# A change to a kernel

A Trainium2 kernel in raw Bass. Each change is traced through the code before it is run; then its result is given, and at the end why.

## The inputs

From the reference program:

~~~python
kernel_name = 'mk_flamingo_gated_d4_seqx_r8_15da02'
~~~

The reference program's inputs, by name, type and shape:

~~~text
x: float32 [4, 256, 256]
ctx_512: float32 [4, 256, 64]
g_xattn: float32 [4]
g_ffn: float32 [4]
L0_xattn_W_k: float32 [64, 64]
L0_xattn_b_k: float32 [64]
L0_xattn_ln_gamma: float32 [256]
L0_xattn_ln_beta: float32 [256]
L0_ffn_router_w: float32 [256, 64]
L0_ffn_router_bias: float32 [64]
L0_ffn_wg: float32 [64, 256, 64]
L0_ffn_wu: float32 [64, 256, 64]
L0_ffn_wd: float32 [64, 64, 256]
L0_ffn_swg: float32 [2, 256, 256]
L0_ffn_swu: float32 [2, 256, 256]
L0_ffn_swd: float32 [2, 256, 256]
L1_ffn_ln1_w: float32 [256]
L1_ffn_ln2_w: float32 [256]
L1_ffn_Wq: float32 [256, 256]
L1_ffn_Wk: float32 [256, 256]
L1_ffn_Wv: float32 [256, 256]
L1_ffn_Wo: float32 [256, 256]
L1_ffn_A: float32 [256, 16]
L1_ffn_B: float32 [16, 1024]
L1_ffn_W_in_base: float32 [1024, 256]
L1_ffn_W_up_base: float32 [1024, 256]
L1_ffn_W_down: float32 [256, 1024]
L2_xattn_W: float32 [1, 128]
L2_xattn_b: float32 [1]
L2_ffn_w1: float32 [1024, 256]
L2_ffn_b1: float32 [1024]
L2_ffn_ln_g: float32 [1024]
L2_ffn_ln_b: float32 [1024]
L2_ffn_w2: float32 [256, 1024]
L2_ffn_b2: float32 [256]
L3_xattn_Wc: float32 [256, 256]
L3_xattn_bc: float32 [256]
L3_ffn_gamma: float32 [256]
L3_ffn_beta: float32 [256]
L3_ffn_mu: float32 [256, 16, 128]
L3_ffn_scale: float32 [1]
L3_ffn_W1: float32 [16, 256, 64]
L3_ffn_b1: float32 [16, 64]
L3_ffn_W2: float32 [16, 64, 256]
L3_ffn_b2: float32 [16, 256]
~~~

## The kernel

This version passes the check below. Parts that the changes do not touch are left out, as marked.

~~~python
from collections import namedtuple
from contextlib import ExitStack
import numpy as np
import concourse.bass as bass
from concourse import mybir
P = 128
ALU = mybir.AluOpType
ACT = mybir.ActivationFunctionType
F32 = mybir.dt.float32
FR = mybir.dt.float32r
BF16 = mybir.dt.bfloat16
I32 = mybir.dt.int32
AX = mybir.AxisListType.X
B, N, D = 4, 256, 256
NT = N // P
DC = D // P
CD = 64
E, F = 64, 64
TOPK = 4
# ... lines 20 to 23 left out
SLOTS = SE * SS
MASKED = -1e30
BIG = 3e38
ROUND = 1.5 * 2.0 ** 23
TOKENS = B * N
T0 = 2 * NT
HALVES = TOKENS // 512
# ... lines 31 to 75 left out
def bank_uses(stream):
# ... lines 77 to 97 left out
    return {key: n for n, (_, _, _, key) in enumerate(sorted(at))}
USES = {stream: bank_uses(stream) for stream in GROUPS}
def maxima_landed(stream, s):
# ... lines 101 to 107 stand in the diff
     "mu_parts", "mu_partsT_ps", "mu_partsT", "mu_spread", "mu_normed", "l3f_xl", "l3f_rs", "l3f_xT_ps", "l3f_xT",
     "logits_ps", "logits_out", "logits_max", "row_parts", "row_partsT_ps", "row_partsT", "row_max_all", "row_max_read",
# ... lines 110 to 128 left out
class Steps:
    def __init__(self, eng, sem):
        self.eng, self.sem, self.n = eng, sem, 0
    def __call__(self, *instructions):
        for ins in instructions:
            ins.then_inc(self.sem, 1)
        self.n += len(instructions)
        self.eng.wait_ge(self.sem, self.n)
def flamingo(nc, I, out):
    with ExitStack() as ctx:
        sems, batch_sems = {}, []
        def once(name):
            if name in STAGES[2]:
                return S(name)
            if name not in sems:
                sems[name] = ctx.enter_context(nc.semaphore(name))
            return sems[name]
        def S(name):
            for names in STAGES:
                if name in names:
                    name = f"of_stage{names.index(name)}"
            if name not in sems:
                sems[name] = ctx.enter_context(nc.semaphore(name))
                batch_sems.append(sems[name])
            return sems[name]
        top = [(nc.sbuf_base + 63) // 64 * 64]
        high = [0]
        def sb(name, shape, dt=F32):
            size = int(np.prod(shape[1:])) * (2 if dt == BF16 else 4)
            t = nc.alloc_sbuf_tensor_at(name, list(shape), dt, offset=top[0])
            top[0] += (size + 31) // 32 * 32
            high[0] = max(high[0], top[0])
            return t
        bank = [ctx.enter_context(nc.psum_tensor(f"bank{k}", [P, 512], F32)) for k in range(8)]
        bankb = [k[:, :].bitcast(BF16) for k in bank]
        xs = sb("xs", [P, B * NT, D])
        ctxs = sb("ctxs", [P, B * NT, CD])
        ident = sb("ident", [P, P])
# ... lines 167 to 171 left out
        gates = sb("gates", [P, 8])
        mst = sb("mst", [P, NT, 3, 32], BF16)
        wkT = sb("wkT", [CD, CD])
        bk_col = sb("bk_col", [CD, 1])
# ... lines 176 to 183 left out
        early = top[0]
# ... lines 185 to 190 left out
        rowsD = {n: sb("row_" + n, [P, D]) for n in
# ... lines 192 to 197 left out
        bn = sb("bn", [P, 2 * T0, 6])
        mv = sb("mv", [P, T0, 2])
        ve = sb("ve", [P, T0])
        vex = sb("vex", [P, 2 * T0])
        rs = sb("rs", [P, 4])
        nw = sb("nw", [P, 4])
        st = sb("st", [P, 16])
# ... lines 205 to 215 left out
        xh = sb("xh", [P, DC, TOKENS], FR)
        comb = sb("comb", [P, TOKENS], FR)
        picks = sb("picks", [P, E // 2, P], BF16)
        pick = [sb(f"pick{k}", [P, P], FR) for k in range(2)]
        SLOTN = 4
# ... lines 221 to 227 left out
        hu = [sb(f"hu{k}", [P, 512]) for k in range(2)]
# ... lines 229 to 247 stand in the diff
        xlo = sb("xlo", [P, DC, TOKENS], FR)
        wh = [sb(f"wh{k}", [P, 3, D], FR) for k in range(2)]
        wl = [sb(f"wl{k}", [P, 3, D], FR) for k in range(2)]
# ... lines 251 to 262 stand in the diff
            l2_raw.append(sb(f"l2_raw{k}", [P, 2048]))
        top[0] = region
        top[0] += DC * TOKENS * 4
        stage = [sb(f"stage{k}", [P, 2048]) for k in range(4)]
        wo = sb("wo", [P, DC, D])
        after_prep = max(top[0], after_experts + 8192)
        top[0] = region
        tern = [sb(f"tern{k}", [P, 2048], BF16) for k in range(2)]
        top[0] = early
# ... lines 272 to 275 left out
        top[0] = region
# ... lines 277 to 280 left out
        top[0] = region
# ... lines 282 to 290 left out
        tmp = sb("tmp", [P, NT, D])
# ... lines 292 to 294 left out
        xT = sb("xT", [P, DC, N])
        qkf = sb("qkf", [P, 2, NT, 512])
        top[0] = max(top[0], after_prep)
# ... lines 298 to 302 left out
        xn = sb("xn", [P, 2, NT, D])
# ... lines 304 to 310 left out
        top[0] = after_late
# ... lines 312 to 328 left out
        top[0] = after_late
        sig1 = sb("sig1", [P, T0, D])
        assert top[0] <= after_operands
        top[0] = after_hT
# ... lines 333 to 337 left out
        top[0] = after_c
# ... lines 339 to 346 left out
        top[0] = at_q2
        xn2 = [sb("xn20", [P, T0, D])]
        top[0] = after_operands
        xn2.append(sb("xn21", [P, T0, D]))
        top[0] = at_q2T
        sig = [sb("sig0", [P, T0, D]), sig1]
        cT8 = sb("cT8", [CD, TOKENS])
        top[0] = after_c
        q1 = sb("q1", [P, T0, D], BF16)
        top[0] = after_c
        mu2 = sb("mu2", [P, DC, SLOTS])
        atT = sb("atT", [P, DC, TOKENS])
        top[0] = after_c
        lg = [sb(f"lg{k}", [P, NT, SLOTS]) for k in range(2)]
# ... lines 361 to 364 left out
        top[0] = after_mu
# ... lines 366 to 368 left out
        top[0] = after_late
# ... lines 370 to 409 left out
        PREP = []
# ... lines 411 to 417 left out
        PREP += blocks_of(stage[3], D, F1, lambda ic, o, n: wdT[:, ic, o:o + n])
# ... lines 419 to 426 stand in the diff
                    eng.sem_clear(range(first, a + 1))
                    first = b
        def end_of_batch(eng):
            eng.sem_inc(once("batch_arrived"), 1)
        @block.sync
        def _(sp):
            W = sp.dma_start
            ld = once("first_loads")
            W(xs[:, :, :], I["x"].rearrange("b (i p) d -> p (b i) d", p=P)).then_inc(once("x_loaded"), 16)
            W(ctxs[:, :, :], I["ctx_512"].rearrange("b (i p) d -> p (b i) d", p=P)).then_inc(once("x_loaded"), 16)
            W(wkT[:, :], I["L0_xattn_W_k"]).then_inc(ld, 16)
            W(bk_col[:, :], I["L0_xattn_b_k"].rearrange("(p a) -> p a", a=1)).then_inc(ld, 16)
            W(bk_row[:, :], I["L0_xattn_b_k"].partition_broadcast(P)).then_inc(ld, 16)
            for n in ("L0_xattn_ln_gamma", "L0_xattn_ln_beta"):
                W(rowsD[n][:, :], I[n].partition_broadcast(P)).then_inc(ld, 16)
            W(gates[:, 0:4], I["g_xattn"].partition_broadcast(P)).then_inc(ld, 16)
            W(gates[:, 4:8], I["g_ffn"].partition_broadcast(P)).then_inc(ld, 16)
            W(rw[:, :, :], I["L0_ffn_router_w"].rearrange("(p c) e -> p c e", c=DC)).then_inc(ld, 16)
            W(rb[:, :], I["L0_ffn_router_bias"].partition_broadcast(P)).then_inc(ld, 16)
            def load_experts(k, pair, shared):
                sem = once(f"experts_loaded{k}")
                for w, name in ((wg[k], "g"), (wu[k], "u")):
                    for e in range(2):
                        if shared is None:
                            src = I["L0_ffn_w" + name].rearrange("(q e) (p c) f -> e q p c f", e=2, c=DC)[e, pair]
                        else:
                            src = I["L0_ffn_sw" + name].rearrange("s (p c) (q e f) -> s q e p c f", c=DC, e=2, f=F)[
# ... lines 454 to 499 left out
            def maxima_to_rows(stream, s):
                t, (L, _, _) = ROOM[stream], GROUPS[stream][s]
                r, _, _ = of_use(stream, ("m", s))
                sp.wait_ge(S(f"left{r % 2}"), r // 2 + 1)
                if L == "l1x":
                    for e in range(2):
                        W(t.qT[64 * e + 48:64 * e + 51, s % 4, 0:4, :], t.mT[12 * e:12 * e + 12, s % 2, :])\
# ... lines 507 to 513 stand in the diff
            sp.wait_ge(S("scores"), tiles_before("A", None))
            W(mun[:, :, :], I["L3_ffn_mu"].rearrange("(c p) e s -> p c (e s)", p=P)).then_inc(once("mu_loaded"), 16)
# ... lines 516 to 522 stand in the diff
            for f in range(2):
                W(w2p[f * SH:(f + 1) * SH, :, :], I["L3_ffn_W2"].rearrange("(q f) h d -> f h q d", f=2)[f]).then_inc(late, 16)
            sp.wait_ge(once("b2s_cleared"), 1)
# ... lines 526 to 528 left out
            sp.sem_inc(once("went_on"), 1)
            for s in range(len(GROUPS["C"])):
                maxima_to_rows("C", s)
            for b in range(B):
                sp.wait_ge(once("x_final"), b * NT + NT)
                sp.sem_inc(once("went_on"), 1)
                W(out.rearrange("b (i p) d -> b p i d", p=P)[b], xs[:, NT * b:NT * b + NT, :]).then_inc(once("x_out"), 16)
            sp.wait_ge(once("x_out"), B * 16)
        def four_transposes(pe, dst, src, ident_, strided=False):
# ... lines 538 to 543 left out
        def _(pe):
# ... lines 545 to 547 left out
            pe.transpose(bank[0][0:CD, 0:CD], wkT[:, :], ident[0:CD, 0:CD]).then_inc(once("wk_turned"), 1)
            pe.wait_ge(once("wkT_ready"), 1)
# ... lines 550 to 605 stand in the diff
                    for j, (w, v) in enumerate(((wh, xh), (wh, xlo), (wl, xh))):
# ... lines 607 to 628 left out
            for h in range(HALVES):
                for m in range(DC):
# ... lines 631 to 636 stand in the diff
                        u = 2 * k + h
                        if u + 1 < 2 * SLOTN:
                            up((u + 1) // 2, (u + 1) % 2, t * 8 + (u + 1), t * SLOTN + (u + 1) // 2)
                        else:
                            up(0, 0, t * 8 + 8, t * SLOTN + SLOTN)
                        down(k, h, t * 8 + u, t * SLOTN + k)
            T = E // 2 // SLOTN
            for u in range(2 * SLOTN):
# ... lines 645 to 650 stand in the diff
                    for m in range(DC):
                        last = pe.transpose(bank[4 + k][:, i * D + m * P:i * D + (m + 1) * P],
                                            yT[:, m, (2 * k + i) * P:(2 * k + i + 1) * P], ident[:, :])
# ... lines 654 to 656 left out
            mm(bank[4][:, 0:2], ones[:, :], st[:, 0:2], start=True, stop=True).then_inc(once("abs_total"), 1)
# ... lines 658 to 799 left out
            def attention(stream):
# ... lines 801 to 812 left out
                def turn_queries(s, m):
# ... lines 814 to 817 left out
                    if L == "l1x":
                        src = t.qst[:, s % 2, :].rearrange("p (i h d) -> p i h d", i=NT, d=64)
# ... lines 820 to 823 left out
                    else:
                        src = t.qst[:, s % 2, 0:NT * 8 * 48].rearrange("p (i h d) -> p i h d", i=NT, d=48)
# ... lines 826 to 831 left out
                def turn_keys(s, m):
# ... lines 833 to 836 left out
                    for j in range(4):
                        for i in range(NT):
# ... lines 839 to 841 left out
                            else:
                                src = kstc if L == "l3x" else kstf[:, s % 2, :].rearrange("p (i h d) -> p i h d", i=NT, d=48)
# ... lines 844 to 1076 left out
                for r in (used[0] - 1, used[0]):
                    pe.wait_ge(S(f"left{r % 2}"), r // 2 + 1)
# ... lines 1079 to 1085 stand in the diff
                        last = pe.transpose(bank[2 * h + cc][:, i * P:(i + 1) * P],
                                            at_f[:, 2 * h + i // NT, i % NT, cc * P:(cc + 1) * P], ident[:, :])
                    last.then_inc(S("atT_ps"), 1)
            for h in range(HALVES):
# ... lines 1090 to 1264 left out
        def _(act):
            def copy(dst, src, scale=1.0):
                return act.activation(dst, src, ACT.Copy, scale=scale)
            act.wait_ge(once("first_loads"), 9 * 16)
            act.activation(gates[:, :], gates[:, :], ACT.Tanh).then_inc(once("gates_ready"), 1)
# ... lines 1270 to 1301 stand in the diff
                act.wait_ge(once("up_used"), u + 1)
                act.activation(sg[k % 2][:, :], bank[4 + n % 4][:, :], ACT.Silu).then_inc(once("gate_used"), 1)
                act.wait_ge(once("hidden_full"), u + 1)
                copy(hhi[k % 2][:, :], hh[k % 2][:, :]).then_inc(once("hidden_high"), 1)
            act.wait_ge(once("picks"), 2)
# ... lines 1307 to 1312 stand in the diff
                    copy(yT[:, m, h * 512:(h + 1) * 512], bank[2 * m + h][:, :]).then_inc(once("experts_out"), 1)
            act.wait_ge(once("l2_loaded"), 2 * 16)
            for k, scratch in enumerate((w1qT, w2qT)):
                act.activation(scratch[:, :, :].rearrange("p c f -> p (c f)"), l2_raw[k][:, :], ACT.Abs, accum_out=st[:, k:k + 1]).then_inc(once("abs_sums"), 1)
            for g, (srcs, dst) in enumerate(PREP + PREPB):
# ... lines 1318 to 1320 left out
                src = (bank if g < len(PREP) else bankb)[g % 4]
                copy(dst, src[:, 0:len(srcs) * P], scale=0.25 if g < DC else 1.0).then_inc(once("prep_done"), 1)
            def x_turned(b):
                act.wait_ge(S("l3f_xT_ps"), b + 1)
                copy(xT3[b % 2][:, :, :], bank[0][:, :].rearrange("p (c t) -> p c t", c=DC)).then_inc(S("l3f_xT"), 1)
# ... lines 1326 to 1360 left out
            def attention(stream):
# ... lines 1362 to 1366 left out
                def norm(b):
                    if b >= 2:
                        act.wait_ge(S("q_parts"), LAST[groups[0][0], b - 2] + 1)
                    for i in range(NT):
                        n = NT * b + i
                        last = act.activation(t.xn[:, b % 2, i, :], xs[:, n, :], ACT.Identity, bias=nmx[:, n:n + 1],
                                              scale=rsx[:, n:n + 1])
# ... lines 1374 to 1462 left out
                                row_maxima_turned(0)
# ... lines 1464 to 1470 stand in the diff
                    copy(atT[:, cc, h * 512:(h + 1) * 512], bank[2 * h + cc][:, :]).then_inc(S("atT"), 1)
            for h in range(HALVES):
                act.wait_ge(S("mod_ps"), h + 1)
                act.activation(modT[:, h * 512:(h + 1) * 512], bank[6 + h][0:R, :], ACT.Tanh).then_inc(S("modT"), 1)
            for h in range(HALVES):
                act.wait_ge(S("c_turned"), h + 1)
                copy(cT8[:, h * 512:(h + 1) * 512], bank[6 + h][0:CD, :]).then_inc(S("cT2"), 1)
            act.wait_ge(S("si"), 1)
            for h in range(HALVES):
                act.wait_ge(S("sj_ps"), h + 1)
                for i in range(T0):
                    act.activation(sig[h][:, i, :], bank[4 + h][:, i // NT * N:(i // NT + 1) * N], ACT.Sigmoid,
                                   bias=l2v[:, T0 * h + i:T0 * h + i + 1]).then_inc(S("l2_sig"), 1)
# ... lines 1484 to 1489 left out
            def l2_normed(h):
                act.wait_ge(S("l2_norm"), h + 1)
                for i in range(T0):
                    act.activation(xn2[h][:, i, :], l2_rows_of(h, i), ACT.Identity, bias=l2v[:, 12 + i:13 + i],
                                   scale=l2v[:, 8 + i:9 + i]).then_inc(S("l2_xn"), 1)
# ... lines 1495 to 1582 left out
        def _(dve):
            V = nc.vector
            ts, tt, stt = V.tensor_scalar, V.tensor_tensor, V.scalar_tensor_tensor
# ... lines 1586 to 1596 left out
            def rsqrt(step, out_, v):
                rsqrt_seed(step, out_, v)
                for _ in range(3):
                    rsqrt_turn(step, out_, v)
            def stats(step, src, *scales, between=None, tiles=NT):
                step(*[V.bn_stats(bn[:, i, :], src(i)) for i in range(tiles)])
                step(*[V.bn_aggr(mv[:, i, :], bn[:, i, :]) for i in range(tiles)])
                step(*[ts(ve[:, tiles * k:tiles * k + tiles], mv[:, 0:tiles, 1], m, a, ALU.mult, ALU.add)
                       for k, (m, a) in enumerate(scales)], *(between() if between else []))
                rsqrt(step, rs[:, 0:tiles * len(scales)], ve[:, 0:tiles * len(scales)])
            def x_rows(i):
                return x3[:, i, :]
            def less_mean_times(out_, src, w, tiles=NT):
                return [stt(out=out_(i), in0=src(i), scalar=mv[:, i, 0:1], in1=w, op0=ALU.subtract, op1=ALU.mult)
                        for i in range(tiles)]
# ... lines 1612 to 1623 left out
            step = step_once = Steps(dve, once("dve_step_prep"))
            dve.wait_ge(once("consts"), 1)
            heads = st[0:96, 0:16]
            step(V.reduce_sum(heads, ident[0:96, 0:96].rearrange("p (s h) -> p h s", h=32)[:, 0:16, :], AX))
            step(V.tensor_copy(sel[:, :, :], heads.unsqueeze(2).broadcast_to([96, 16, P])))
            dve.sem_inc(once("sel_ready"), 1)
# ... lines 1630 to 1683 stand in the diff
            dve.sem_inc(once("up_used"), 2)
            dve.wait_ge(once("rest_loads"), REST * 16)
            def rest_of_hidden(k, u):
                dve.wait_ge(once("hidden_high"), u + 1)
                tt(hlo[k % 2][:, :], hh[k % 2][:, :], hhi[k % 2][:, :].bitcast(F32), ALU.subtract)\
                    .then_inc(once("hidden_made"), 1)
            with dve.Fori(0, E // 2 // SLOTN) as t:
                for k in range(2 * SLOTN):
# ... lines 1692 to 1694 left out
                    tt(hu[k % 2][:, :], bank[4 + (n + 1) % 4][:, :], sg[k % 2][:, :], ALU.mult).then_inc(once("up_used"), 1)
# ... lines 1696 to 1698 left out
                    tt(hh[k % 2][:, :], bank[4 + (n + 2) % 4][:, :], hu[k % 2][:, :], ALU.mult).then_inc(once("hidden_full"), 1)
                    rest_of_hidden(k, u)
            for k in range(2 * SLOTN):
                n, u = 3 * k, E + k
# ... lines 1703 to 1705 left out
                tt(hh[k % 2][:, :], bank[4 + (n + 1) % 4][:, :], sg[k % 2][:, :], ALU.mult).then_inc(once("up_used"), 1)
# ... lines 1707 to 1712 stand in the diff
                stt(out=rows, in0=bank[4 + k][:, :].rearrange("p (i d) -> p i d", i=2), scalar=gates[:, 4:5], in1=rows,
                    op0=ALU.mult, op1=ALU.add).then_inc(once("xs_updated"), 1)
            dve.wait_ge(once("abs_total"), 1)
            step(ts(wdq[:, :], bank[4][:, 0:2], 1.0 / (F1 * D), 1e-5, ALU.mult, ALU.max))
            step(V.reciprocal(st[:, 2:4], wdq[:, :]))
            for k in range(2):
# ... lines 1719 to 1721 left out
                ts(tern[k][:, :], w, ROUND, None, ALU.subtract).then_inc(once("ternary"), 1)
# ... lines 1723 to 1729 left out
            def norm_tokens(step, p):
                rows, tiles = xs[:, T0 * p:T0 * p + T0, :], range(T0)
# ... lines 1732 to 1795 left out
            def attention(step, stream):
# ... lines 1797 to 1856 left out
                def between(b, n):
# ... lines 1858 to 1957 left out
                                row_max_read(step, 0)
# ... lines 1959 to 1965 stand in the diff
                   for i in range(2 * T0)])
            step(ts(l2v[:, 0:8], l2v[:, 0:8], l2b[:, 0:1], None, ALU.add), V.memset(l2v[:, 56:57], -ROUND),
                 ts(rowsD["L2_ffn_b2"][:, :], rowsD["L2_ffn_b2"][:, :], gates[:, 6:7], None, ALU.mult))
            dve.sem_inc(S("si"), 1)
            dve.sem_inc(S("l2_bias_row"), 1)
            for h in range(HALVES):
# ... lines 1972 to 1975 left out
            def hidden(h, f):
                n = 8 * h + f
                dve.wait_ge(S("ffn_silu"), n + 1)
                tt(gu[:, h, f, :], bank[2 * (n % 2) + 1][:, :], sgf[n % 2][:, :], ALU.mult).then_inc(S("ffn_gu"), 1)
# ... lines 1980 to 1997 left out
            tiles = range(T0)
# ... lines 1999 to 2157 left out
        def _(pool):
# ... lines 2159 to 2178 left out
            step(G.memset(picks[:, :, :], 0.0))
# ... lines 2180 to 2200 stand in the diff
                for m, cols in enumerate((slice(0, 2), slice(2, 3))):
                    if m == 0:
                        pool.wait_ge(once("up_made"), 2 * q + 2)
                    else:
                        pool.wait_ge(once("hidden_used"), 2 * q + 2)
                        if not shared:
                            pool.sem_inc(once("went_on"), 1)
                            G.tensor_copy(pick[k % 2][:, :], picks[:, q, :]).then_inc(once("pick_ready"), 1)
                        else:
                            pool.sem_inc(once("pick_ready"), 1)
                    pool.sem_inc(once("went_on"), 1)
                    G.tensor_copy(high[:, cols, :], wraw[k][:, cols, :]).then_inc(once("weights_high"), 1)
                    pool.wait_ge(once("weights_high"), 2 * q + (m + 1))
# ... lines 2214 to 2224 stand in the diff
            step(G.memset(kstx[:, :, :, :], 1.0))
# ... lines 2226 to 2231 left out
            def attention(step, stream):
# ... lines 2233 to 2271 left out
                def queries(s):
# ... lines 2273 to 2280 left out
                    else:
                        src = t.xn[:, b % 2] if L == "l3x" else qkf[:, b % 2, :, 0:D]
# ... lines 2283 to 2320 left out
                for sl in range(-4, S_ + (1 if stream == "A" else 2)):
# ... lines 2322 to 2340 left out
                    if stream == "A":
                        for b in range(B):
# ... lines 2343 to 2349 stand in the diff
            pool.sem_inc(S("mu_squares"), 1)
            def l2_bias(h):
                rows = xs[:, T0 * h:T0 * h + T0, :]
# ... lines 2353 to 2358 left out
            pool.wait_ge(S("ffn_down"), T0 * HALVES)
# ... lines 2360 to 2387 left out
~~~

## The check

Each version is built for the chip and then run in the instruction-level simulator with its race detector on. The run must end, and the outputs must be finite and agree with the reference within bounds. A version can fail by a data race, a semaphore race, a deadlock, NaN or inf, wrong values, a read of memory that it has not written, or a refusal by the build. The simulator fills memory that was never written with NaN and refuses most reads of bytes that still belong to an earlier tile.

## Change 1, to the kernel above

~~~diff
--- before.py
+++ after.py
@@ -101,7 +101,7 @@
     return 16 * sum(2 if GROUPS[stream][n][0] == "l1x" else 1 for n in range(s % 2, s + 1, 2))
 STAGES = (
     ("p0", "xT_ps", "xT", "kvT_ps", "kv_ps", "kvT", "kv", "xn", "oT_ps", "sim_ps", "l0_ln_done", "l0_exp",
-     "router_ps", "router_max", "router_exp", "comb", "comb_ps", "comb_high"),
+     "router_ps", "router_max", "router_exp", "comb", "comb_ps", "comb_high", "comb_low", "x_split"),
     ("q_parts", "kx_parts", "kf_parts", "made", "left0", "left1", "q_scores", "maxed", "max_parts", "landed0",
      "landed1", "scores", "probs", "pv", "vx", "vf", "xn_made", "ln_x", "key_ones", "at_done", "l1f_xn", "l1f_in", "atT_ps", "atT",
      "mod_ps", "modT", "mh", "ffn_up", "ffn_silu", "ffn_gu", "ffn_down", "ffn_out", "mu_squares", "mu_products",
@@ -229,19 +229,19 @@
         hh = [sb(f"hh{k}", [P, 512]) for k in range(2)]
         after_hidden = top[0]
         top[0] = hidden_at
-        c0 = sb("c0", [P, T0, CD])
-        kv = sb("kv", [P, T0, CD])
-        oT = sb("oT", [CD, T0 * P])
+        after_experts = after_hidden
+        top[0] = after_experts + 8192
         rw = sb("rw", [P, DC, E])
         rb = sb("rb", [P, E])
-        lg0 = sb("lg0", [P, T0, E])
-        lb0 = sb("lb0", [P, T0, E + TOPK])
-        lr0 = sb("lr0", [P, T0, E + TOPK])
-        cb0 = sb("cb0", [P, T0, E])
-        ct0 = sb("ct0", [P, T0, E])
-        ct2 = sb("ct2", [P, T0, 2, E])
-        m8 = sb("m8", [P, T0, 8])
-        after_experts = max(top[0], after_hidden)
+        First = namedtuple("First", "c cT kvT kv xn xT oT tmp lg lb lr cb ct ct2 m8 bn mv ve rs least st")
+        first = [First(c=sb(f"c0{h}", [P, T0, CD]), cT=sb(f"cT0{h}", [CD, T0 * P]), kvT=sb(f"kvT{h}", [CD, T0 * P]),
+                       kv=sb(f"kv{h}", [P, T0, CD]), xn=sb(f"xn0{h}", [P, T0, D]), xT=sb(f"xT0{h}", [P, DC, T0 * P]),
+                       oT=sb(f"oT{h}", [CD, T0 * P]), tmp=sb(f"tmp0{h}", [P, T0, D]), lg=sb(f"lg0{h}", [P, T0, E]),
+                       lb=sb(f"lb0{h}", [P, T0, E + TOPK]), lr=sb(f"lr0{h}", [P, T0, E + TOPK]), cb=sb(f"cb0{h}", [P, T0, E]),
+                       ct=sb(f"ct0{h}", [P, T0, E]), ct2=sb(f"ct2{h}", [P, T0, 2, E]), m8=sb(f"m8{h}", [P, T0, 8]),
+                       bn=sb(f"bn0{h}", [P, T0, 6]), mv=sb(f"mv0{h}", [P, T0, 2]), ve=sb(f"ve0{h}", [P, T0]),
+                       rs=sb(f"rs0{h}", [P, T0]), least=sb(f"least{h}", [P, T0]), st=sb(f"st0{h}", [P, 16]))
+                 for h in range(HALVES)]
         top[0] = region
         yT = sb("yT", [P, DC, TOKENS])
         top[0] = early
@@ -251,12 +251,6 @@
         hhi = [sb(f"hhi{k}", [P, 512], FR) for k in range(2)]
         hlo = [sb(f"hlo{k}", [P, 512], FR) for k in range(2)]
         assert top[0] <= early + 32 * 1024
-        top[0] = early + DC * TOKENS * 4
-        xn0 = sb("xn0", [P, T0, D])
-        tmp0 = sb("tmp0", [P, T0, D])
-        xT0 = sb("xT0", [P, DC, T0 * P])
-        cT0 = sb("cT0", [CD, T0 * P])
-        kvT = sb("kvT", [CD, T0 * P])
         l2_raw = []
         for k, place in enumerate((at_wqkvT, after_experts)):
             top[0] = place
@@ -419,8 +413,9 @@
         PREPB = blocks_of(tern[0], F1, D, lambda ic, o, n: w1qT[:, ic, o:o + n])
         PREPB += blocks_of(tern[1], D, F1, lambda ic, o, n: w2qT[:, ic, o:o + n])
         REST = len(rowsD) - 2 + 8
-        def clear(eng):
-            nums = sorted(s.num for s in batch_sems)
+        def clear(eng, spared=()):
+            spared = [S(n).num for n in spared]
+            nums = sorted(s.num for s in batch_sems if s.num not in spared)
             first = nums[0]
             for a, b in zip(nums, nums[1:] + [None]):
                 if b != a + 1:
@@ -507,7 +502,7 @@
                             .then_inc(S(f"landed{s % 2}"), 16)
                 else:
                     W(t.qT[96:99, s % 4, :, :], t.mT[0:24, s % 2, :]).then_inc(S(f"landed{s % 2}"), 16)
-            sp.wait_ge(once("batch_cleared"), B // 2)
+            sp.wait_ge(once("batch_cleared"), 1)
             sp.sem_inc(once("went_on"), 1)
             for s in range(len(GROUPS["A"])):
                 maxima_to_rows("A", s)
@@ -516,7 +511,7 @@
             for n in rowsF:
                 W(rowsF[n][:, :], I[n].partition_broadcast(P)).then_inc(once("late_rows"), 16)
             end_of_batch(sp)
-            sp.wait_ge(once("batch_cleared"), B // 2 + 1)
+            sp.wait_ge(once("batch_cleared"), 2)
             sp.sem_inc(once("went_on"), 1)
             sp.wait_ge(S("ffn_down"), T0 * HALVES)
             late = once("late_loads")
@@ -550,56 +545,75 @@
             def keep_clock(k, n):
                 for _ in range(n):
                     mm(bank[k][:, :], identb[:, :], mask_q[:, :, :], start=True, stop=True, skip_group_check=True)
-            def transposes0(first_bank, strided=False):
+            def contexts(h):
+                t = first[h]
+                pe.wait_ge(S("c_ready"), h + 1)
+                for i in range(T0):
+                    last = pe.transpose(bank[h][0:CD, i * P:(i + 1) * P], t.c[:, i, :], ident[:, :])
+                last.then_inc(S("p0"), 1)
+                pe.wait_ge(S("cT"), h + 1)
+                mm(bank[2 + h][0:CD, :], wkT[:, :], t.cT[:, :], start=True, stop=True).then_inc(S("kvT_ps"), 1)
+                for i in range(T0):
+                    last = mm(bank[4 + h][:, i * CD:(i + 1) * CD], t.cT[:, i * P:(i + 1) * P], wkT[:, :], start=True, stop=True)
+                last.then_inc(S("kv_ps"), 1)
+            def turn_tokens(h, n, banks, strided=False):
+                t = first[h]
+                pe.wait_ge(S("xn"), n)
                 for cc in range(DC):
                     for i in range(T0):
-                        src = xn0[:, i, cc:D:DC] if strided else xn0[:, i, cc * P:(cc + 1) * P]
-                        last = pe.transpose(bank[first_bank + cc][:, i * P:(i + 1) * P], src, ident[:, :])
+                        src = t.xn[:, i, cc:D:DC] if strided else t.xn[:, i, cc * P:(cc + 1) * P]
+                        last = pe.transpose(bank[banks[cc]][:, i * P:(i + 1) * P], src, ident[:, :])
                     last.then_inc(S("xT_ps"), 1)
-            with pe.Fori(0, B // 2) as b:
-                pe.wait_ge(S("c_ready"), 1)
-                for i in range(T0):
-                    last = pe.transpose(bank[0][0:CD, i * P:(i + 1) * P], c0[:, i, :], ident[:, :])
-                last.then_inc(S("p0"), 1)
-                pe.wait_ge(S("cT"), 1)
-                mm(bank[1][0:CD, :], wkT[:, :], cT0[:, :], start=True, stop=True).then_inc(S("kvT_ps"), 1)
-                for i in range(T0):
-                    last = mm(bank[2][:, i * CD:(i + 1) * CD], cT0[:, i * P:(i + 1) * P], wkT[:, :], start=True, stop=True)
-                last.then_inc(S("kv_ps"), 1)
-                pe.wait_ge(S("xn"), 1)
-                transposes0(3)
-                pe.wait_ge(S("kv"), 1)
-                pe.wait_ge(S("xT"), 2)
+            def attend(h):
+                t = first[h]
+                pe.wait_ge(S("kv"), h + 1)
+                pe.wait_ge(S("xT"), 2 * (h + 1))
+                pe.wait_ge(S("kvT"), h + 1)
                 for bb in range(2):
                     for j in range(DC):
-                        last = mm(bank[5][0:CD, bb * N:(bb + 1) * N], kv[:, 2 * bb + j, :], xT0[:, j, bb * N:(bb + 1) * N],
+                        last = mm(bank[2 + h][0:CD, bb * N:(bb + 1) * N], t.kv[:, 2 * bb + j, :], t.xT[:, j, bb * N:(bb + 1) * N],
                                   start=j == 0, stop=j == DC - 1)
                 last.then_inc(S("oT_ps"), 1)
-                pe.wait_ge(S("oT"), 1)
-                pe.wait_ge(S("kvT"), 1)
+                pe.wait_ge(S("oT"), h + 1)
                 for i in range(T0):
-                    mm(bank[6 + i // 2][:, i % 2 * N:(i % 2 + 1) * N], oT[:, i * P:(i + 1) * P],
-                       kvT[:, i // 2 * N:(i // 2 + 1) * N], start=True, stop=True).then_inc(S("sim_ps"), 1)
-                pe.wait_ge(S("xn"), 2)
-                transposes0(0, True)
-                pe.wait_ge(S("xT"), 4)
+                    mm(bank[(6, 4)[h] + i // 2][:, i % 2 * N:(i % 2 + 1) * N], t.oT[:, i * P:(i + 1) * P],
+                       t.kvT[:, i // 2 * N:(i // 2 + 1) * N], start=True, stop=True).then_inc(S("sim_ps"), 1)
+            def route(h):
+                t = first[h]
+                pe.wait_ge(S("xT"), 2 * (3 + h))
                 for i in range(T0):
                     for cc in range(DC):
-                        last = mm(bank[2][:, i * E:(i + 1) * E], xT0[:, cc, i * P:(i + 1) * P], rw[:, cc, :],
+                        last = mm(bank[(6, 4)[h]][:, i * E:(i + 1) * E], t.xT[:, cc, i * P:(i + 1) * P], rw[:, cc, :],
                                   start=cc == 0, stop=cc == DC - 1)
                 last.then_inc(S("router_ps"), 1)
-                pe.wait_ge(S("comb"), 1)
+            def turn_combine(h):
+                t = first[h]
+                pe.wait_ge(S("comb"), h + 1)
+                if h > 0:
+                    pe.wait_ge(S("comb_low"), h)
                 for i in range(T0):
-                    last = pe.transpose(bank[3][:, i * P:(i + 1) * P], ct2[:, i, :, :], ident[:, :])
+                    last = pe.transpose(bank[7][:, i * P:(i + 1) * P], t.ct2[:, i, :, :], ident[:, :])
                 last.then_inc(S("comb_ps"), 1)
-                end_of_batch(pe)
-                pe.wait_ge(once("batch_cleared"), b + 1)
+            contexts(0)
+            contexts(1)
+            turn_tokens(0, 1, (6, 7))
+            attend(0)
+            turn_tokens(1, 2, (0, 1))
+            attend(1)
+            turn_tokens(0, 3, (0, 1), True)
+            route(0)
+            turn_tokens(1, 4, (2, 3), True)
+            route(1)
+            turn_combine(0)
+            turn_combine(1)
             def up(k, h, u, pair, shared=False):
                 n = 3 * (2 * k + h)
                 tok = slice(h * 512, (h + 1) * 512)
                 if h == 0:
                     pe.wait_ge(once("weights_split"), pair + 1)
-                if not (isinstance(u, int) and u == 0):
+                if isinstance(u, int) and u == 0:
+                    pe.wait_ge(S("x_split"), 1)
+                else:
                     pe.wait_ge(once("gate_used"), u)
                     pe.wait_ge(once("hidden_made"), u)
                 for m, made in ((0, "gate_made"), (1, "up_made")):
@@ -631,6 +645,9 @@
                     mm(bank[2 * m + h][:, :], zero_w[:, :], mask_q[:, :, :], start=True, stop=False,
                        skip_group_check=True)
             up(0, 0, 0, 0)
+            pe.wait_ge(S("x_split"), HALVES)
+            pe.wait_ge(S("comb_low"), HALVES)
+            end_of_batch(pe)
             with pe.Fori(0, E // 2 // SLOTN) as t:
                 for k in range(SLOTN):
                     for h in range(HALVES):
@@ -645,6 +662,7 @@
                 if u + 1 < 2 * SLOTN:
                     up((u + 1) // 2, (u + 1) % 2, T * 8 + u + 1, T * SLOTN + (u + 1) // 2, shared=True)
                 down(u // 2, u % 2, T * 8 + u, T * SLOTN + u // 2, last_pair=u // 2 == SLOTN - 1)
+            pe.wait_ge(once("batch_cleared"), 1)
             pe.wait_ge(once("experts_out"), 2 * HALVES)
             for k in range(4):
                 for i in range(2):
@@ -1079,7 +1097,7 @@
             attention("A")
             pe.wait_ge(S("at_done"), 2 * B)
             end_of_batch(pe)
-            pe.wait_ge(once("batch_cleared"), B // 2 + 1)
+            pe.wait_ge(once("batch_cleared"), 2)
             for h in range(HALVES):
                 for cc in range(DC):
                     for i in range(T0):
@@ -1270,32 +1288,48 @@
             act.wait_ge(once("wk_turned"), 1)
             copy(wkT[:, :], bank[0][0:CD, 0:CD]).then_inc(once("wkT_ready"), 1)
             act.wait_ge(once("x_loaded"), 32)
-            with act.Fori(0, B // 2) as b:
-                copy(c0[:, :, :], ctxs[:, bass.ts(b, T0), :]).then_inc(S("c_ready"), 1)
-                act.wait_ge(S("p0"), 1)
-                copy(cT0[:, :], bank[0][0:CD, :]).then_inc(S("cT"), 1)
-                act.wait_ge(S("kvT_ps"), 1)
-                act.activation(kvT[:, :], bank[1][0:CD, :], ACT.Identity, bias=bk_col[:, 0:1]).then_inc(S("kvT"), 1)
+            for h, t in enumerate(first):
+                copy(t.c[:, :, :], ctxs[:, T0 * h:T0 * h + T0, :]).then_inc(S("c_ready"), 1)
+            for h, t in enumerate(first):
+                act.wait_ge(S("p0"), h + 1)
+                copy(t.cT[:, :], bank[h][0:CD, :]).then_inc(S("cT"), 1)
+                act.wait_ge(S("kvT_ps"), h + 1)
+                act.activation(t.kvT[:, :], bank[2 + h][0:CD, :], ACT.Identity, bias=bk_col[:, 0:1]).then_inc(S("kvT"), 1)
+            def tokens_turned(h, n, banks):
                 for cc in range(DC):
-                    act.wait_ge(S("xT_ps"), cc + 1)
-                    copy(xT0[:, cc, :], bank[3 + cc][:, :]).then_inc(S("xT"), 1)
-                act.wait_ge(S("oT_ps"), 1)
-                copy(oT[:, :], bank[5][0:CD, :], scale=float(D) ** -0.5).then_inc(S("oT"), 1)
-                act.wait_ge(S("l0_ln_done"), 1)
+                    act.wait_ge(S("xT_ps"), DC * (n - 1) + cc + 1)
+                    copy(first[h].xT[:, cc, :], bank[banks[cc]][:, :]).then_inc(S("xT"), 1)
+            def attended(h):
+                act.wait_ge(S("oT_ps"), h + 1)
+                copy(first[h].oT[:, :], bank[2 + h][0:CD, :], scale=float(D) ** -0.5).then_inc(S("oT"), 1)
+            def exps0(h):
+                t = first[h]
+                act.wait_ge(S("l0_ln_done"), h + 1)
                 for i in range(T0):
-                    act.activation(tmp0[:, i, :], tmp0[:, i, :], ACT.Exp, bias=nw[:, i:i + 1],
-                                   accum_out=st[:, i:i + 1]).then_inc(S("l0_exp"), 1)
-                for cc in range(DC):
-                    act.wait_ge(S("xT_ps"), DC + cc + 1)
-                    copy(xT0[:, cc, :], bank[cc][:, :]).then_inc(S("xT"), 1)
-                act.wait_ge(S("router_max"), 1)
+                    act.activation(t.tmp[:, i, :], t.tmp[:, i, :], ACT.Exp, bias=t.least[:, i:i + 1],
+                                   accum_out=t.st[:, i:i + 1]).then_inc(S("l0_exp"), 1)
+            def route_exps(h):
+                t = first[h]
+                act.wait_ge(S("router_max"), h + 1)
                 for i in range(T0):
-                    act.activation(cb0[:, i, :], lg0[:, i, :], ACT.Exp, bias=st[:, 12 + i:13 + i]).then_inc(S("router_exp"), 1)
-                act.wait_ge(S("comb_ps"), 1)
-                copy(comb[:, bass.ts(b, T0 * P)], bank[3][:, :]).then_inc(S("comb_high"), 1)
-                act.wait_ge(S("comb_high"), 1)
-                end_of_batch(act)
-                act.wait_ge(once("batch_cleared"), b + 1)
+                    act.activation(t.cb[:, i, :], t.lg[:, i, :], ACT.Exp, bias=t.st[:, 12 + i:13 + i]).then_inc(S("router_exp"), 1)
+            def combine_high(h):
+                act.wait_ge(S("comb_ps"), h + 1)
+                copy(comb[:, T0 * P * h:T0 * P * (h + 1)], bank[7][:, :]).then_inc(S("comb_high"), 1)
+            tokens_turned(0, 1, (6, 7))
+            attended(0)
+            tokens_turned(1, 2, (0, 1))
+            attended(1)
+            exps0(0)
+            exps0(1)
+            tokens_turned(0, 3, (0, 1))
+            route_exps(0)
+            tokens_turned(1, 4, (2, 3))
+            route_exps(1)
+            combine_high(0)
+            combine_high(1)
+            act.wait_ge(S("comb_high"), HALVES)
+            end_of_batch(act)
             def gate(k, u):
                 n = 3 * k
                 act.wait_ge(once("gate_made"), u + 1)
@@ -1307,6 +1341,7 @@
             with act.Fori(0, PAIRS // SLOTN) as t:
                 for k in range(2 * SLOTN):
                     gate(k, t * 8 + k)
+            act.wait_ge(once("batch_cleared"), 1)
             act.wait_ge(once("hidden_used"), 2 * PAIRS + 4)
             for h in range(HALVES):
                 for m in range(DC):
@@ -1464,7 +1499,7 @@
             act.wait_ge(once("prepared"), 1)
             attention("A")
             end_of_batch(act)
-            act.wait_ge(once("batch_cleared"), B // 2 + 1)
+            act.wait_ge(once("batch_cleared"), 2)
             for h in range(HALVES):
                 for cc in range(DC):
                     act.wait_ge(S("atT_ps"), 2 * h + cc + 1)
@@ -1630,54 +1665,79 @@
             dve.wait_ge(once("x_loaded"), 32)
             dve.wait_ge(once("first_loads"), 9 * 16)
             dve.wait_ge(once("gates_ready"), 1)
-            with dve.Fori(0, B // 2) as b:
-                step = Steps(dve, S("dve_step"))
-                rows = xs[:, bass.ts(b, T0), :]
-                def norm0():
-                    stats(step, lambda i: rows[:, i, :], (1.0, 1e-5), tiles=T0)
-                    step(*[ts(xn0[:, i, :], rows[:, i, :], mv[:, i, 0:1], rs[:, i:i + 1], ALU.subtract, ALU.mult)
-                           for i in range(T0)])
-                    dve.sem_inc(S("xn"), 1)
-                norm0()
-                dve.wait_ge(S("kv_ps"), 1)
-                tt(kv[:, :, :], bank[2][:, 0:T0 * CD].rearrange("p (i d) -> p i d", i=T0),
+            step = Steps(dve, S("dve_step"))
+            def stats0(t, src, eps, between=()):
+                step(*[V.bn_stats(t.bn[:, i, :], src(i)) for i in range(T0)])
+                step(*[V.bn_aggr(t.mv[:, i, :], t.bn[:, i, :]) for i in range(T0)])
+                step(ts(t.ve[:, :], t.mv[:, :, 1], 1.0, eps, ALU.mult, ALU.add),
+                     *[stt(out=t.tmp[:, i, :], in0=src(i), scalar=t.mv[:, i, 0:1], in1=w, op0=ALU.subtract, op1=ALU.mult)
+                       for w in between for i in range(T0)])
+                rsqrt(step, t.rs[:, :], t.ve[:, :])
+            def norm0(h):
+                t, rows = first[h], xs[:, T0 * h:T0 * h + T0, :]
+                stats0(t, lambda i: rows[:, i, :], 1e-5)
+                step(*[ts(t.xn[:, i, :], rows[:, i, :], t.mv[:, i, 0:1], t.rs[:, i:i + 1], ALU.subtract, ALU.mult)
+                       for i in range(T0)])
+                dve.sem_inc(S("xn"), 1)
+            def keys0(h):
+                dve.wait_ge(S("kv_ps"), h + 1)
+                tt(first[h].kv[:, :, :], bank[4 + h][:, 0:T0 * CD].rearrange("p (i d) -> p i d", i=T0),
                    bk_row[:, :].unsqueeze(1).broadcast_to([P, T0, CD]), ALU.add).then_inc(S("kv"), 1)
-                dve.wait_ge(S("sim_ps"), T0)
-                sims = lambda i: bank[6 + i // 2][:, i % 2 * N:(i % 2 + 1) * N]
-                stats(step, sims, (1.0, 1e-6), tiles=T0,
-                      between=lambda: less_mean_times(lambda i: tmp0[:, i, :], sims, rowsD["L0_xattn_ln_gamma"][:, :], T0))
-                step(*[stt(out=tmp0[:, i, :], in0=tmp0[:, i, :], scalar=rs[:, i:i + 1], in1=rowsD["L0_xattn_ln_beta"][:, :],
+            def scores0(h):
+                t = first[h]
+                dve.wait_ge(S("sim_ps"), T0 * (h + 1))
+                stats0(t, lambda i: bank[(6, 4)[h] + i // 2][:, i % 2 * N:(i % 2 + 1) * N], 1e-6,
+                       between=[rowsD["L0_xattn_ln_gamma"][:, :]])
+                step(*[stt(out=t.tmp[:, i, :], in0=t.tmp[:, i, :], scalar=t.rs[:, i:i + 1],
+                           in1=rowsD["L0_xattn_ln_beta"][:, :], op0=ALU.mult, op1=ALU.add) for i in range(T0)])
+                step(V.tensor_reduce(t.least[:, :], t.tmp[:, :, :], AX, ALU.max, negate=True))
+                dve.sem_inc(S("l0_ln_done"), 1)
+            def add_attended0(h):
+                t, rows = first[h], xs[:, T0 * h:T0 * h + T0, :]
+                dve.wait_ge(S("l0_exp"), T0 * (h + 1))
+                step(V.reciprocal(t.st[:, 4:8], t.st[:, 0:4]))
+                step(ts(t.st[:, 4:8], t.st[:, 4:8], gates[:, 0:1], None, ALU.mult))
+                step(*[stt(out=rows[:, i, :], in0=t.tmp[:, i, :], scalar=t.st[:, 4 + i:5 + i], in1=rows[:, i, :],
                            op0=ALU.mult, op1=ALU.add) for i in range(T0)])
-                step(V.tensor_reduce(nw[:, 0:T0], tmp0[:, :, :], AX, ALU.max, negate=True))
-                dve.sem_inc(S("l0_ln_done"), 1)
-                dve.wait_ge(S("l0_exp"), T0)
-                step(V.reciprocal(st[:, 4:8], st[:, 0:4]))
-                step(ts(st[:, 4:8], st[:, 4:8], gates[:, 0:1], None, ALU.mult))
-                step(*[stt(out=rows[:, i, :], in0=tmp0[:, i, :], scalar=st[:, 4 + i:5 + i], in1=rows[:, i, :],
-                           op0=ALU.mult, op1=ALU.add) for i in range(T0)])
-                norm0()
-                dve.wait_ge(S("router_ps"), 1)
-                step(V.tensor_copy(lg0[:, :, :], bank[2][:, 0:T0 * E].rearrange("p (i e) -> p i e", i=T0)),
-                     V.memset(lb0[:, :, E:E + TOPK], -BIG))
-                step(tt(lb0[:, :, 0:E], lg0[:, :, :], rb[:, :].unsqueeze(1).broadcast_to([P, T0, E]), ALU.add),
-                     V.tensor_reduce(st[:, 12:16], lg0[:, :, :], AX, ALU.max, negate=True))
+            def chosen(h):
+                t = first[h]
+                dve.wait_ge(S("router_ps"), h + 1)
+                step(V.tensor_copy(t.lg[:, :, :], bank[(6, 4)[h]][:, 0:T0 * E].rearrange("p (i e) -> p i e", i=T0)),
+                     V.memset(t.lb[:, :, E:E + TOPK], -BIG))
+                step(tt(t.lb[:, :, 0:E], t.lg[:, :, :], rb[:, :].unsqueeze(1).broadcast_to([P, T0, E]), ALU.add),
+                     V.tensor_reduce(t.st[:, 12:16], t.lg[:, :, :], AX, ALU.max, negate=True))
                 dve.sem_inc(S("router_max"), 1)
-                step(*[V.max(m8[:, i, :], lb0[:, i, 0:E]) for i in range(T0)])
-                step(V.memset(m8[:, :, TOPK:8], -BIG))
-                step(*[V.match_replace(lr0[:, i, :], m8[:, i, :], lb0[:, i, :], BIG) for i in range(T0)])
-                step(tt(ct0[:, :, :], lr0[:, :, 0:E], lb0[:, :, 0:E], ALU.not_equal))
-                dve.wait_ge(S("router_exp"), T0)
-                step(tt(ct0[:, :, :], ct0[:, :, :], cb0[:, :, :], ALU.mult))
-                step(V.reduce_sum(st[:, 0:4], ct0[:, :, :], AX))
-                step(V.reciprocal(st[:, 4:8], st[:, 0:4]))
-                step(*[tt(ct2[:, :, k, :], ct0[:, :, :], st[:, 4:8].unsqueeze(2).broadcast_to([P, T0, E]), ALU.mult)
+                step(*[V.max(t.m8[:, i, :], t.lb[:, i, 0:E]) for i in range(T0)])
+                step(V.memset(t.m8[:, :, TOPK:8], -BIG))
+                step(*[V.match_replace(t.lr[:, i, :], t.m8[:, i, :], t.lb[:, i, :], BIG) for i in range(T0)])
+                step(tt(t.ct[:, :, :], t.lr[:, :, 0:E], t.lb[:, :, 0:E], ALU.not_equal))
+                dve.wait_ge(S("router_exp"), T0 * (h + 1))
+                step(tt(t.ct[:, :, :], t.ct[:, :, :], t.cb[:, :, :], ALU.mult))
+                step(V.reduce_sum(t.st[:, 0:4], t.ct[:, :, :], AX))
+                step(V.reciprocal(t.st[:, 4:8], t.st[:, 0:4]))
+                step(*[tt(t.ct2[:, :, k, :], t.ct[:, :, :], t.st[:, 4:8].unsqueeze(2).broadcast_to([P, T0, E]), ALU.mult)
                        for k in range(2)])
                 dve.sem_inc(S("comb"), 1)
-                dve.wait_ge(S("comb_high"), 1)
-                low = comb[E:2 * E, bass.ts(b, T0 * P)]
-                step(tt(low, bank[3][E:2 * E, :], low.bitcast(F32), ALU.subtract))
-                end_of_batch(dve)
-                dve.wait_ge(once("batch_cleared"), b + 1)
+            def combine_low(h):
+                dve.wait_ge(S("comb_high"), h + 1)
+                low = comb[E:2 * E, T0 * P * h:T0 * P * (h + 1)]
+                tt(low, bank[7][E:2 * E, :], low.bitcast(F32), ALU.subtract).then_inc(S("comb_low"), 1)
+            norm0(0)
+            keys0(0)
+            norm0(1)
+            keys0(1)
+            scores0(0)
+            scores0(1)
+            add_attended0(0)
+            norm0(0)
+            add_attended0(1)
+            norm0(1)
+            chosen(0)
+            chosen(1)
+            combine_low(0)
+            combine_low(1)
+            dve.wait_ge(S("comb_low"), HALVES)
+            end_of_batch(dve)
             step = step_once
             dve.wait_ge(once("picks"), 2)
             dve.sem_inc(once("hidden_made"), 1)
@@ -1707,6 +1767,7 @@
                 dve.wait_ge(once("up_used"), u + 3)
                 dve.sem_inc(once("hidden_full"), 1)
                 rest_of_hidden(k, u)
+            dve.wait_ge(once("batch_cleared"), 1)
             for k in range(4):
                 dve.wait_ge(once("y_rows"), k + 1)
                 rows = xs[:, 2 * k:2 * k + 2, :]
@@ -1959,7 +2020,7 @@
             step = Steps(dve, S("dve_step"))
             attention(step, "A")
             end_of_batch(dve)
-            dve.wait_ge(once("batch_cleared"), B // 2 + 1)
+            dve.wait_ge(once("batch_cleared"), 2)
             step = Steps(dve, S("dve_step"))
             step(*[V.tensor_tensor_reduce(out=sgf[0][:, i * CD:(i + 1) * CD], in0=ctxs[:, i, :], in1=l2wi[:, :], scale=1.0,
                                           scalar=0.0, op0=ALU.mult, op1=ALU.add, accum_out=l2v[:, i:i + 1])
@@ -2180,21 +2241,20 @@
             for k in range(2):
                 t = picks[:, 0:E // 2, :].rearrange("p q (e f) -> p q e f", e=2)
                 select(t, ALU.not_equal, 1.0, -E * k, [[-2, E // 2], [-1, 2], [0, F]])
-            def end_loop(arrived):
+            def end_loop(arrived, spared=()):
                 pool.wait_ge(once("batch_arrived"), arrived)
                 pool.sem_inc(once("went_on"), 1)
-                clear(pool)
+                clear(pool, spared)
                 pool.sem_inc(once("batch_cleared"), 1)
-            with pool.Fori(0, B // 2) as b:
-                step = Steps(pool, S("pool_step_b"))
-                pool.wait_ge(S("xT"), 4)
-                high = xh[:, :, bass.ts(b, T0 * P)]
-                step(G.tensor_copy(high, xT0[:, :, :]))
-                step(G.tensor_tensor(xlo[:, :, bass.ts(b, T0 * P)], xT0[:, :, :], high.bitcast(F32), ALU.subtract))
-                end_loop(b * 3 + 3)
             pool.sem_inc(once("picks"), 2)
             pool.sem_inc(once("hidden_used"), 4)
             pool.sem_inc(once("up_made"), 4)
+            def split_tokens(h):
+                pool.wait_ge(S("xT"), 2 * (3 + h))
+                high = xh[:, :, T0 * P * h:T0 * P * (h + 1)]
+                step(G.tensor_copy(high, first[h].xT[:, :, :]))
+                step(G.tensor_tensor(xlo[:, :, T0 * P * h:T0 * P * (h + 1)], first[h].xT[:, :, :], high.bitcast(F32), ALU.subtract))
+                pool.sem_inc(S("x_split"), 1)
             def split(t, k, shared=False):
                 pool.wait_ge(once(f"experts_loaded{k}"), t * (5 * 16) + 5 * 16)
                 q, high, low = t * SLOTN + k, wh[k % 2], wl[k % 2]
@@ -2214,11 +2274,18 @@
                     pool.sem_inc(once("went_on"), 1)
                     G.tensor_tensor(low[:, cols, :], wraw[k][:, cols, :], high[:, cols, :].bitcast(F32), ALU.subtract)\
                         .then_inc(once(("weights_split", "downs_split")[m]), 1)
-            with pool.Fori(0, E // 2 // SLOTN) as t:
+            step = Steps(pool, S("pool_step_b"))
+            for k in range(SLOTN):
+                if k == 2:
+                    split_tokens(0)
+                    split_tokens(1)
+                split(0, k)
+            with pool.Fori(1, E // 2 // SLOTN) as t:
                 for k in range(SLOTN):
                     split(t, k)
             for k in range(SLOTN):
                 split(E // 2 // SLOTN, k, shared=True)
+            end_loop(3, [n for n in STAGES[2] if n])
             pool.wait_ge(once("hidden_used"), 2 * PAIRS + 4)
             step = Steps(pool, S("pool_step_b"))
             step(G.memset(qst[:, :, :], 0.0))
@@ -2343,7 +2410,7 @@
                             if sl == LAST["l1x", b] + 2:
                                 rows_in(b)
             attention(step, "A")
-            end_loop(6 + 4)
+            end_loop(3 + 4)
             step = Steps(pool, S("pool_step_b"))
             pool.wait_ge(once("mu_loaded"), 16)
             step(G.tensor_tensor(mu2[:, :, :], mun[:, :, :], mun[:, :, :], ALU.mult))
~~~

### Trace

1. The diff, in order.
 - STAGES[0] gains `comb_low` (index 18) and `x_split` (index 19).
 - Layout: `after_experts = after_hidden`. At `after_experts + 8192` come `rw`, `rb` and two `First` sets. `xn0`, `tmp0`, `xT0`, `cT0`, `kvT` leave the `early` region.
 - `clear` takes `spared`.
 - SP waits for `batch_cleared` 1 and 2, instead of `B // 2` and `B // 2 + 1`; PE, ACT and DVE wait for 1 and 2, instead of `b + 1` in their loops and `B // 2 + 1`.
 - PE: the loop becomes `contexts`, `turn_tokens`, `attend`, `route`, `turn_combine` on banks 0-7. `up` waits for `x_split`, and the arrival moves after `up(0, 0, 0, 0)`.
 - ACT and DVE: the same work is unrolled over h = 0, 1, with private scratch.
 - Pool: `split_tokens` goes inside the first trip of `split`; `Fori` starts at 1; `end_loop(3, ...)` follows the splits, and later comes `end_loop(3 + 4)`.

2. Shapes. T0 = 4, T0*P = 512, TOKENS = 1024, HALVES = 2. The 21 `First` fields match the 21 keywords. One set takes 27776 bytes for the large fields (`c` through `ct2`) and 416 for the small ones, 28192 in all, so 56384 for two. The total address is not formable, because `region` and the late buffers are left out. `l2_raw[1]` is 2048*4 = 8192 bytes at `after_experts`, so it ends exactly where `rw` starts. `wh` and `wl` used to lie over the `early + 8192` scratch; that scratch has moved, so early splits no longer overwrite token data.

3. Can stale scratch be read? `t.st[:, 0:4]` comes from the `Exp` `accum_out`, 4:8 from `reciprocal`, 12:16 from `tensor_reduce`. `t.least` is written before `l0_ln_done`. `t.lb[:, :, E:E + TOPK]` has its memset in a step before `match_replace`. `t.ve`, `t.mv` and `t.bn` are written in order inside `stats0`, each `step` waiting. Does `accum_out` rely on earlier contents? In the old loop the second batch reused `st` without a clear, so an adding output would have given wrong sums there. Every first read has its writer.

4. PSUM, first part.
 - `contexts(0)` writes banks 0, 2, 4; `contexts(1)` writes 1, 3, 5. Bank 0 held the `wk` transpose, and PE waited for `wkT_ready`.
 - `turn_tokens(0, 1, (6, 7))` uses fresh banks in this section.
 - `attend(0)` waits for kv 1, xT 2, kvT 1, then overwrites bank 2, which ACT read for kvT. Its scores go to 6 and 7, which ACT read for xT before xT reached 2.
 - `turn_tokens(1, 2, (0, 1))` follows cT 2, so both context copies are finished.
 - `attend(1)` overwrites bank 3 after kvT 2, and banks 4 and 5 after kv 2, the DVE's reads of both.
 No two engines meet there.

5. PSUM, second part.
 - `turn_tokens(0, 3, (0, 1), True)` follows xT 4.
 - `route(0)` writes bank 6, which `scores0(0)` read; PE has waited for xn 3, which DVE raises after both `scores0` calls.
 - `turn_tokens(1, 4, (2, 3), True)` overwrites the banks ACT copied to oT; PE waited for oT 2.
 - `route(1)` writes bank 4, last read by `scores0(1)`, also before xn 3.
 - `turn_combine(0)` uses bank 7. `turn_combine(1)` reuses it after comb_low 1, and that DVE read itself followed comb_high 1. Thus ACT's and DVE's first reads are both over.
 The Trainium skill's PSUM page warns that two engines on one bank and quadrant collide, even in two reads; here DVE's `comb_high` wait also keeps those two reads apart.

6. SBUF reuse. The second `norm0(0)` rewrites `t.xn`, which PE's transposes read. It follows l0_exp 4, and ACT issues those exps only after waiting for xT_ps 4 in `tokens_turned(1, 2, ...)`. ACT rewrites `first[0].xT` in `tokens_turned(0, 3, ...)` after oT_ps 1 in `attended(0)`; PE's reading matmuls precede that increment, and the skill's TensorE page says matmuls complete in program order. Half 1 has oT_ps 2. `split_tokens(h)` waits for xT 6 or 8, the final values for its half, and nothing later in the stage rewrites that half.

7. Does the unrolled order deadlock? DVE runs norm 0, keys 0, norm 1, keys 1, then scores. PE's contexts need only ACT, so kv_ps reaches 2. ACT's two `attended` calls precede both exps; scores 1 therefore gets sim_ps 8. DVE runs chosen 0 and chosen 1 before `combine_low(0)`. ACT's `route_exps(1)` needs router_max 2, from chosen 1, which needs router_ps 2; PE gives that before any combine transpose. Then `combine_high(0)`, `combine_low(0)`, `turn_combine(1)`, `combine_high(1)`, `combine_low(1)` follow. The chain ends.

8. Does Pool stall before `split_tokens`? At q = 0 it needs up_made 2 and hidden_used 2; at q = 1 it needs 4 and 4. Both are seeded by `sem_inc(..., 4)`. At k = 2 it first splits both halves, and only then needs up_made 6 from PE. PE's `up(0, 0, 0, 0)` has weights_split 1 from q = 0 and x_split 1. The next trips, t = 1 through 7 with q = 4..31, keep the old formulas; shared t = 8 is unchanged. `experts_loaded{k}` waits for 80 at t = 0 and 160 at t = 1. No trip is skipped.

9. Expert start. The printed uses place the first gate in bank 4, up in 5 and combine spread in 6. PE has comb 2 by then, so DVE has finished its bank 4 and 6 router reads. Half 0 of `comb` is complete at comb_low 1. Half 1 uses n = 3, starting with bank 7, still possibly read by `combine_low(1)`: PE waits for comb_low 2 and x_split 2 before the loop. Zeroing banks 0-3 follows xT 8, after ACT's last copies. The matmul body is partly left out; its visible bank formula agrees.

10. Clear. Could Pool clear a semaphore still being waited on? `end_loop(3)` needs PE's arrival after comb_low and x_split, ACT's after comb_high 2, DVE's after comb_low 2. All stage-0 waits precede these. During expert work DVE uses `step_once`, outside the batch. Pool's `pool_step_b` count of 4 is already waited, and a new `Steps` starts at zero. No engine waits for the clear until its expert loop ends, so the last split can finish. SP, PE, ACT and DVE all wait for 1 before later S names; arrivals 3 + 4 then match PE, ACT, DVE and SP.

11. Could index 18 or 19 hit an expert name of STAGES[2]? That tuple is left out. On stage 1 the same indices are `key_ones` and `at_done`, which attention A uses. The old clears came before the experts and after A, so a live expert count at those indices would have reached A uncleared in the passing code. That argues against a collision, and `if n` is consistent with blank padding. Hidden SP waits cannot be checked.

12. Forecast: the printed lines show no fault. The riskiest new overlap is Pool clearing while experts run, closed by three arrivals plus `spared`; next is bank 7, closed by `pe.wait_ge(S("comb_low"), HALVES)`. The remaining doubt is the hidden stage tuple and layout. A pass is expected.

Verdict before the run: it passes the check (chance of passing: 77 in 100).

### Result

The version passed the check. It also gave the right result on a Trainium2 chip.

## Why change 1 passed

A near version failed with a data race:

~~~text
RaceCondition: Single-core race (core 0)
READ(otr_201) without proper synchronization with prior op WRITE(otr_201) which is Activation instruction #478, but this READ is only synchronized with Activation instructions through #477.
Prior Instruction I-7572 : ACT Activation wait:S[of_stage3]>=109 out=[dt.float32@otr_201_set:[[1024, 128], [1, 512]]] in=[dt.float32@bank5_set:[[512, 128], [1, 512]], 0, 1, 0] func=ActivationFunctionType.Copy  update:S[oT]++1
[cut]
~~~

From that version to this one:

~~~diff
--- before.py
+++ after.py
@@ -414,6 +414,7 @@
         PREPB += blocks_of(tern[1], D, F1, lambda ic, o, n: w2qT[:, ic, o:o + n])
         REST = len(rowsD) - 2 + 8
-        def clear(eng, names):
-            nums = sorted(S(n).num for n in names)
+        def clear(eng, spared=()):
+            spared = [S(n).num for n in spared]
+            nums = sorted(s.num for s in batch_sems if s.num not in spared)
             first = nums[0]
             for a, b in zip(nums, nums[1:] + [None]):
@@ -2241,8 +2242,8 @@
                 t = picks[:, 0:E // 2, :].rearrange("p q (e f) -> p q e f", e=2)
                 select(t, ALU.not_equal, 1.0, -E * k, [[-2, E // 2], [-1, 2], [0, F]])
-            def end_loop(arrived, names):
+            def end_loop(arrived, spared=()):
                 pool.wait_ge(once("batch_arrived"), arrived)
                 pool.sem_inc(once("went_on"), 1)
-                clear(pool, names)
+                clear(pool, spared)
                 pool.sem_inc(once("batch_cleared"), 1)
             pool.sem_inc(once("picks"), 2)
@@ -2285,5 +2286,5 @@
             for k in range(SLOTN):
                 split(E // 2 // SLOTN, k, shared=True)
-            end_loop(3, STAGES[0] + ("dve_step", "pool_step_b"))
+            end_loop(3, [n for n in STAGES[2] if n])
             pool.wait_ge(once("hidden_used"), 2 * PAIRS + 4)
             step = Steps(pool, S("pool_step_b"))
@@ -2410,5 +2411,5 @@
                                 rows_in(b)
             attention(step, "A")
-            end_loop(3 + 4, tuple(f"of_stage{n}" for n in range(max(len(names) for names in STAGES))) + ("dve_step", "pool_step_b"))
+            end_loop(3 + 4)
             step = Steps(pool, S("pool_step_b"))
             pool.wait_ge(once("mu_loaded"), 16)
~~~

The easiest thing to lose was the reset of a semaphore that no stage tuple renames. `S(name)` appends every new semaphore to `batch_sems`, but only names found in `STAGES` become `of_stage…`. The first tuple is printed in full and holds `oT_ps`, not `oT`, `cT` or `c_ready`. The message prints `update:S[oT]++1`, so `oT` keeps its own name, and it is used again after layer 0.

`attended(0)` and `attended(1)` leave `oT` at 2. This version clears `s for s in batch_sems if s.num not in spared`, and spares only the names of `STAGES[2]`, so `oT` restarts at 0.

The near version cleared `STAGES[0] + ("dve_step", "pool_step_b")`, and later the `of_stage…` names with the same two. Neither list holds `oT`. Its leftover 2 can satisfy a later wait before the ACT copy into `otr_201` finishes, which fits a READ synchronized only through #477 against write #478.

The deciding rule comes from the code: counts that restart at zero need a clear of every reused semaphore. The message does not name the reading engine, likely PE, nor does the print show whether stage A or a later one reads it.

The trace in hindsight. The forecast was right. Steps 4 to 7 closed the banks, the scratch reuse and the order between engines, and step 10 closed the clear's arrivals. Step 10 asked only whether a live semaphore could be cleared. It did not ask whether every reused one is cleared, so `oT`, outside the printed first tuple, went untested; the near version broke there. Steps 2, 9 and 11 rested partly on left-out lines: the layout total, the matmul body, the hidden stage tuple and hidden SP waits. The pass settles those doubts for this version in the simulator, and the chip run gave the right result.

To carry over. When a change moves or narrows a bulk semaphore clear, list every semaphore reused after it with counts that restart at zero, including those that keep their own name outside the stage tuples, and check that each is cleared while live ones are spared.
